# A change to a kernel

A Trainium2 kernel in raw Bass. Each change is traced through the code before it is run; then its result is given, and at the end why.

## The inputs

From the reference program:

~~~python
kernel_name = 'mk_adaln_d2_jaxref_r8_555c92'
~~~

The reference program's inputs, by name, type and shape:

~~~text
L0_attn_x: float32 [2, 1024, 128]
L0_attn_wqkv: float32 [128, 3072]
L0_attn_wo: float32 [1024, 128]
L0_ffn_w1s: float32 [128, 512]
L0_ffn_w2s: float32 [128, 512]
L0_ffn_w3s: float32 [512, 128]
L0_ffn_W1: float32 [8, 128, 512]
L0_ffn_W2: float32 [8, 128, 512]
L0_ffn_W3: float32 [8, 512, 128]
L0_ffn_Wg: float32 [128, 8]
L0_c: float32 [2, 128]
L0_wmod: float32 [128, 768]
L1_attn_wq: float32 [128, 128]
L1_attn_aq: float32 [16, 128]
L1_attn_bq: float32 [128, 16]
L1_attn_wk: float32 [128, 128]
L1_attn_ak: float32 [16, 128]
L1_attn_bk: float32 [128, 16]
L1_attn_wv: float32 [128, 128]
L1_attn_av: float32 [16, 128]
L1_attn_bv: float32 [128, 16]
L1_attn_wo: float32 [128, 128]
L1_attn_ao: float32 [16, 128]
L1_attn_bo: float32 [128, 16]
L1_ffn_gate_w: float32 [8, 128]
L1_ffn_w1: float32 [8, 128, 512]
L1_ffn_w2: float32 [8, 512, 128]
L1_c: float32 [2, 128]
L1_wmod: float32 [128, 768]
~~~

## The kernel

This version passes the check below. Parts that the changes do not touch are left out, as marked.

~~~python
from contextlib import ExitStack
import numpy as np
import concourse.bass as bass
from concourse import mybir
ALU = mybir.AluOpType
ACT = mybir.ActivationFunctionType
F32 = mybir.dt.float32
F16 = mybir.dt.float16
# ... lines 9 to 14 stand in the diff
H = 16
HD0, HD1 = 64, 8
FF = 512
FC = FF // P
NE = 8
# ... lines 20 to 23 left out
BANK = 512
EPS = 1e-5
MASKED = -1e30
SA, CA, GA, SB, CB, GB = range(6)
FIRST = 0
ORDER = [0, 2, 4, 6, 7, 5, 3, 1]
class Core:
    def __init__(self, nc):
        self.nc = nc
        self.n = 0
    def scope(self):
        return Scope(self)
class Scope(ExitStack):
    def __init__(self, core):
        super().__init__()
        self.core = core
# ... lines 40 to 42 left out
    def sbuf(self, name, shape, dt):
        return self.enter_context(self.core.nc.sbuf_tensor(self._name(name), shape, dt))
    def psum(self, name, shape, dt=F32):
        return self.enter_context(self.core.nc.psum_tensor(self._name(name), shape, dt))
    def sem(self, name):
        handle = self.enter_context(self.core.nc.semaphore(self._name(name)))
        self.callback(lambda: self.core.nc.gpsimd.sem_clear(handle))
        return handle
    def gpsimd_dma_sem(self, name):
        return self.core.nc.alloc_semaphore(self._name(name))
# ... lines 53 to 76 stand in the diff
            pool.memset(c.causal[:], 0.0).then_inc(made, 1)
            pool.wait_ge(made, 2)
            pool.affine_select(out=c.identf[:], in_=c.identf[:], compare_op=ALU.not_equal, fill=1.0, base=0,
                               pattern=[[-1, P]], channel_multiplier=1).then_inc(made, 1)
            pool.affine_select(out=c.causal[:], in_=c.causal[:], compare_op=ALU.is_ge, fill=MASKED, base=0,
                               pattern=[[-1, P]], channel_multiplier=1).then_inc(made, 1)
# ... lines 83 to 116 stand in the diff
            dve.wait_ge(exped, 1)
            dve.tensor_scalar(ex[:], ex[:], 1.0, None, ALU.add).then_inc(step, 1)
            dve.wait_ge(step, 1)
            dve.reciprocal(ex[:], ex[:]).then_inc(step, 1)
# ... lines 121 to 137 stand in the diff
                dve.wait_ge(step, n + 2)
                dve.tensor_tensor(mag, mag, gate, ALU.max).then_inc(step, 1)
                dve.tensor_scalar(sgn, sgn, -1.0, None, ALU.add).then_inc(step, 1)
                dve.wait_ge(step, n + 4)
                dve.tensor_scalar(mag, mag, 0.25, None, ALU.max).then_inc(step, 1)
# ... lines 143 to 149 stand in the diff
        sq = s.sbuf("sq", [P, NT, D], F32)
        mean = s.sbuf("mean", [P, NT], F32)
        var = s.sbuf("var", [P, NT], F32)
        xT = [s.psum(f"xT{i}", [P, BANK]) for i in range(4)]
# ... lines 154 to 185 stand in the diff
                act.activation(c.hT[:, q * BANK:(q + 1) * BANK], xT[q][:], ACT.Identity,
                               bias=mod[:, shift, b:b + 1], scale=mod[:, scale, b:b + 1])
        @block.tensor
        def _(pe):
            for q in range(4):
                pe.wait_ge(xhat, q + 1)
                for k in range(per_bank):
                    last = pe.transpose(xT[q][:, k * P:(k + 1) * P], xc[:, q * per_bank + k, :], c.identf[:])
                last.then_inc(turned, 1)
def project_rope(core, c, b, wqkv, rope, Qp, Kp, V):
# ... lines 196 to 198 left out
    RING = QK
    LAG = 2
    with core.scope() as s:
# ... lines 202 to 208 left out
        (h_ready, projected, rope_read, v_read, roped, hi_done, lo_done, t_done, t_read) = (
            s.sem(n) for n in ("h_ready", "projected", "rope_read", "v_read", "roped", "hi_done", "lo_done",
                               "t_done", "t_read"))
        block = s.block()
        LOOPS = TPB // 2
# ... lines 214 to 318 left out
def attend(core, c, U, Qp, Kp, V, ctxT, q_orders, k_heads):
    HW = P // U
    LOOPS = H // U // 2
    TILES = 2 * TPB
    tiles = [(a, i) for a in range(2) for i in ORDER]
# ... lines 324 to 331 left out
    through = [U * sum(chunks[:p + 1]) // 2 for p in range(TILES)]
    INVERT, CONTEXT, COPY, NORMALISE = 2, 3, U + 3, U + 4
    with core.scope() as s:
# ... lines 335 to 347 left out
        staged = [s.sem(f"staged{i}") for i in range(2)]
        (scored, maxed, exped, t_done, inv_made, inv_ready, inv_copied, pv_done, ctx_done) = (
            s.sem(n) for n in ("scored", "maxed", "exped", "t_done", "inv_made", "inv_ready", "inv_copied",
                               "pv_done", "ctx_done"))
        evac = [s.sem(f"evac{i}") for i in range(2)]
        block = s.block()
        DMAS = (1 if q_orders == 1 else 3) + 2
# ... lines 355 to 379 left out
        def _(sp):
            def load(u, a):
                heads = bass.ds(u * U, U)
                sp.dma_start(Qs[a][:, 0], Qp[:, heads, :]).then_inc(staged[a], 16)
                if q_orders == 2:
                    sp.dma_start(Qs[a][0:HD0, 1], Qp[HD0:P, heads, :]).then_inc(staged[a], 16)
                    sp.dma_start(Qs[a][HD0:P, 1], Qp[0:HD0, heads, :]).then_inc(staged[a], 16)
                sp.dma_start(Ks[a][:], Kp[:, bass.ds(u * k_heads, k_heads), :]).then_inc(staged[a], 16)
                sp.dma_start(Vs[a][:].rearrange("p t h d -> p t (h d)"), V[:, :, bass.ds(u * P, P)]).then_inc(staged[a], 16)
# ... lines 389 to 490 left out
def project_out(core, c, b, layer, units, ctxT, wo):
    HALF = S // BANK
    with core.scope() as s:
        y = [s.sbuf(f"y{i}", [P, BANK], F32) for i in range(HALF)]
        y_ps = [s.psum(f"y_ps{i}", [P, BANK]) for i in range(HALF)]
        yT = [s.psum(f"yT{i}", [P, BANK]) for i in range(HALF)]
        summed, gated, turned = (s.sem(n) for n in ("summed", "gated", "turned"))
        block = s.block()
        @block.tensor
        def _(pe):
# ... lines 501 to 505 left out
            for half in range(HALF):
                pe.wait_ge(gated, half + 1)
# ... lines 508 to 511 left out
        def _(act):
            for half in range(HALF):
                act.wait_ge(summed, half + 1)
                act.activation(y[half][:], y_ps[half][:], ACT.Copy, scale=c.mod[layer][:, GA, b:b + 1])\
                   .then_inc(gated, 1)
        @block.vector
        def _(dve):
            for half in range(HALF):
                dve.wait_ge(turned, half + 1)
                t0 = b * TPB + half * (BANK // P)
                xs = c.x[:, t0:t0 + BANK // P, :].rearrange("p t d -> p (t d)")
                dve.tensor_tensor(xs, yT[half][:], xs, ALU.add)
SLOT_TILES = NT + NE
class Routing:
    def __init__(self, core, s):
        self.slot = s.sbuf("slot", [P, NT], mybir.dt.uint32)
        self.expert = s.sbuf("expert", [P, SLOT_TILES], mybir.dt.int32)
        self.h = s.sbuf("h", [P, NT, D], F32)
# ... lines 530 to 536 stand in the diff
        place = s.sbuf("place", [P, NE], F32)
        steps_k = s.sbuf("steps_k", [P, NT], F32)
        tile_no = s.sbuf("tile_no", [P, SLOT_TILES], F32)
        ones = s.sbuf("ones", [P, P], F32)
        before = s.sbuf("before", [P, P], F32)
# ... lines 542 to 546 left out
        tiles = s.sbuf("tiles", [P, NE], F32)
# ... lines 548 to 552 left out
        logits = s.psum("logits", [P, NT * 4, NE])
        rank = s.psum("rank", [P, BANK])
        count = s.psum("count", [P, BANK])
        hx = [s.psum(f"hx{i}", [P, BANK]) for i in range(4)]
        loaded, placed, zeroed, scored, step, ranked, turned = (
            s.sem(n) for n in ("loaded", "placed", "zeroed", "scored", "step", "ranked", "turned"))
# ... lines 559 to 569 stand in the diff
                      allow_small_or_imprecise_dtypes=True)
            pool.iota(steps_k[:], pattern=[[P, NT]], base=0, channel_multiplier=0,
                      allow_small_or_imprecise_dtypes=True)
            pool.iota(tile_no[:], pattern=[[1, SLOT_TILES]], base=0, channel_multiplier=0,
# ... lines 574 to 579 left out
        def _(pe):
            pe.wait_ge(loaded, 16)
# ... lines 582 to 593 left out
        def _(act):
            act.wait_ge(turned, 1)
            for q in range(4):
                act.copy(r.h[:, 4 * q:4 * q + 4, :].rearrange("p t d -> p (t d)"), hx[q][:])
        @block.vector
        def _(dve):
# ... lines 600 to 618 left out
            dve.tensor_tensor(flat[3], flat[2], flat[1], ALU.subtract).then_inc(ranked, 1)
# ... lines 620 to 628 left out
            link(dve.tensor_tensor(upto[:], upto[:], mask[:], ALU.mult))
            link(dve.tensor_reduce(slot_f[:], upto[:].rearrange("p e t -> p t e"), AX_X, ALU.add))
            dve.tensor_copy(r.slot[:], slot_f[:])
            link(dve.tensor_tensor(past[:], tile_no[:].unsqueeze(2).broadcast_to([P, SLOT_TILES, NE]),
                                   end[:].unsqueeze(1).broadcast_to([P, SLOT_TILES, NE]), ALU.is_ge))
# ... lines 634 to 661 stand in the diff
    with core.scope() as s:
        def ring(name, shape, n=2):
            return [s.sbuf(f"{name}{i}", shape, F32) for i in range(n)]
        x_in, w_up, w_up2, w_down = (ring(n, shape, AHEAD) for n, shape in
                                     (("x_in", [P, D]), ("w_up", [P, FF]), ("w_up2", [P, FF]), ("w_down", [P, FC, D])))
        xT, y_out, gelu, hidden = (ring(n, shape) for n, shape in
                                   (("xT", [P, P]), ("y_out", [P, D]), ("gelu", [P, FC, P]), ("hidden", [P, FC, P])))
        xT_ps, u_ps, u2_ps, y_ps = ([s.psum(f"{n}{i}", [P, FC, P]) for i in range(2)]
                                    for n in ("xT_ps", "u_ps", "u2_ps", "y_ps"))
        x_staged, w_staged = ([s.sem(f"{n}{i}") for i in range(AHEAD)] for n in ("x_staged", "w_staged"))
        stored = [s.sem(f"stored{i}") for i in range(2)]
        x_turned, x_ready, upped, gelued, hidden_ready, y_ready, y_copied = (
            s.sem(n) for n in ("x_turned", "x_ready", "upped", "gelued", "hidden_ready", "y_ready", "y_copied"))
        block = s.block()
# ... lines 676 to 678 left out
        def _(sp):
            def load(it, k):
                t, a, _ = ring_of(it, k)
                sp.dma_start(x_in[a][:], r.x_sorted[bass.ds(t * P, P), :]).then_inc(x_staged[a], 16)
                e = sp.value_load(r.expert[0:1, bass.ds(t, 1)], min_val=0, max_val=NE - 1)
                sp.dma_start(w_up[a][:], up(e)).then_inc(w_staged[a], 16)
                sp.dma_start(w_up2[a][:], up2(e)).then_inc(w_staged[a], 16)
                sp.dma_start(w_down[a][:], down(e)).then_inc(w_staged[a], 16)
# ... lines 687 to 741 left out
        def _(act):
            with act.Fori(0, LOOPS, 1) as it:
                for k in range(AHEAD):
                    t, a, _ = ring_of(it, k)
                    act.wait_ge(upped, 2 * t + 1)
                    act.wait_ge(hidden_ready, t + 1)
                    act.activation(gelu[a % 2][:], u_ps[a % 2][:], ACT.Gelu).then_inc(gelued, 1)
        @block.vector
        def _(dve):
# ... lines 751 to 753 left out
            for i in range(2):
                dve.sem_inc(stored[i], 16)
# ... lines 756 to 759 left out
            def hide(it, k):
                t, a, _ = ring_of(it, k)
                dve.wait_ge(gelued, t + 1)
                dve.wait_ge(upped, 2 * t + 2)
                dve.tensor_tensor(hidden[a % 2][:], u2_ps[a % 2][:], gelu[a % 2][:], ALU.mult).then_inc(hidden_ready, 1)
            def y_copy(it, k):
                t, a, _ = ring_of(it, k)
                dve.wait_ge(y_ready, t + 1)
                dve.wait_ge(stored[a % 2], (2 * it + k // 2 + 1) * 16)
                dve.tensor_copy(y_out[a % 2][:], y_ps[a % 2][:, 0, :]).then_inc(y_copied, 1)
# ... lines 770 to 777 left out
            for k in range(AHEAD):
                if k + 1 < AHEAD:
                    hide(LOOPS - 1, k + 1)
# ... lines 781 to 910 stand in the diff
        @block.vector
# ... lines 912 to 920 stand in the diff
            for b in range(B):
                part = acc[:, b * TPB:(b + 1) * TPB, :]
                dve.tensor_tensor(part, part, c.gate_b[layer][:, b, :].unsqueeze(1).broadcast_to([P, TPB, D]),
                                  ALU.mult).then_inc(scaled, 1)
# ... lines 925 to 939 stand in the diff
        a_qkv = s.sbuf("a_qkv", [RANK, 3, D], F32)
        b_qkv = s.sbuf("b_qkv", [RANK, 3, D], F32)
        a_o = s.sbuf("a_o", [RANK, 4, P], F32)
        b_o = s.sbuf("b_o", [RANK, D], F32)
        low_qkv = s.psum("low_qkv", [P, 3, D])
        low_o = s.psum("low_o", [P, 4, D])
        loaded, product = s.sem("loaded"), s.sem("product")
        block = s.block()
        loads = ((a_qkv, "a_qkv"), (b_qkv, "b_qkv"), (a_o, "a_o"), (b_o, "b_o"), (wqkv, "w_qkv"), (wo, "w_o"))
        @block.sync
        def _(sp):
            for buffer, name in loads:
                sp.dma_start(buffer[:], ins["lora_" + name]).then_inc(loaded, 16)
        @block.tensor
        def _(pe):
            pe.wait_ge(loaded, 16 * len(loads))
            for j in range(3):
                last = pe.matmul(low_qkv[:, j, :], a_qkv[:, j, :], b_qkv[:, j, :], start=True, stop=True)
            last.then_inc(product, 1)
            for g in range(4):
                last = pe.matmul(low_o[:, g, :], a_o[:, g, :], b_o[:], start=True, stop=True)
            last.then_inc(product, 1)
        @block.vector
        def _(dve):
            dve.wait_ge(loaded, 16 * len(loads))
            dve.wait_ge(product, 2)
            dve.scalar_tensor_tensor(out=wqkv[:], in0=low_qkv[:], scalar=1.0 / RANK, in1=wqkv[:],
                                     op0=ALU.mult, op1=ALU.add)
            dve.scalar_tensor_tensor(out=wo[:], in0=low_o[:], scalar=1.0 / RANK, in1=wo[:],
                                     op0=ALU.mult, op1=ALU.add)
def project_narrow(core, c, b, wqkv, Qp, Kp, V):
    G = 4
    LOOPS = TPB // 2
# ... lines 973 to 980 left out
        block = s.block()
# ... lines 982 to 1044 left out
class Choice:
    def __init__(self, core, s):
        self.token = s.sbuf("token", [P, B, NE, 2], mybir.dt.uint32)
        nc = core.nc
        self.rows = nc.dram_tensor("rows", [NT * P, D + NE], F32).ap()
        self.slots = nc.dram_tensor("slots", [B, NE, TOPK], mybir.dt.uint32).ap()
def route_experts_choice(core, c, ins, r, out):
    with core.scope() as s:
        I32 = mybir.dt.int32
        wg = s.sbuf("wg", [P, NE], F32)
# ... lines 1055 to 1074 left out
        slot, high, low = (s.sbuf(n, [P, NT * NE], I32) for n in ("slot", "high", "low"))
# ... lines 1076 to 1084 left out
        loaded, tabled, scored, exped, step, counted, totaled, turned, rowed, stored, listed, hot, linked = (
            s.sem(n) for n in ("loaded", "tabled", "scored", "exped", "step", "counted", "totaled", "turned",
                               "rowed", "stored", "listed", "hot", "linked"))
        block = s.block()
# ... lines 1089 to 1136 left out
        def _(act):
            act.wait_ge(step, 2)
            act.activation(prob[:], prob[:], ACT.Exp).then_inc(exped, 1)
            for q in range(4):
                act.wait_ge(scored, q + 2)
                act.copy(row[:, 4 * q:4 * q + 4, 0:D], hx[q][:].rearrange("p (t d) -> p t d", d=D)).then_inc(rowed, 1)
            act.wait_ge(step, 5)
            act.copy(row[:, :, D:D + NE], prob[:]).then_inc(rowed, 1)
        @block.gpsimd
        def _(pool):
            pool.wait_ge(tabled, 64)
            pool.wait_ge(step, 10)
            numbered = hot_low[:].rearrange("p t e a -> p t (e a)")
            pool.tensor_tensor(numbered, numbered, ids[:].unsqueeze(2).broadcast_to([P, NT, NE * A]), ALU.mult)\
                .then_inc(hot, 1)
# ... lines 1152 to 1226 left out
def chosen_experts(core, c, w1, w2, r, out):
    RING = 4
    LOOPS = NE // RING
    TILES = B * 2
    out_rows = out.rearrange("b s d -> (b s) d")
    with core.scope() as s:
        rows = [s.sbuf(f"rows{i}", [P, TILES, D + NE], F32) for i in range(RING)]
        w_up = [s.sbuf(f"w_up{i}", [P, FF], F32) for i in range(RING)]
        w_down = [s.sbuf(f"w_down{i}", [P, FC, D], F32) for i in range(RING)]
        y_out = [s.sbuf(f"y_out{i}", [P, TILES, D], F32) for i in range(RING)]
        xT = [s.sbuf(f"xT{i}", [P, BANK], F32) for i in range(2)]
        hidden = [s.sbuf(f"hidden{i}", [P, FC, BANK], F32) for i in range(2)]
        u_ps = [s.psum(f"u_ps{i}", [P, BANK]) for i in range(FC)]
        xT_ps = [s.psum(f"xT_ps{i}", [P, BANK]) for i in range(2)]
        y_ps = [s.psum(f"y_ps{i}", [P, TILES, D]) for i in range(2)]
        gathered = [s.gpsimd_dma_sem(f"gathered{i}") for i in range(RING)]
        added = s.gpsimd_dma_sem("added")
        staged = [s.sem(f"staged{i}") for i in range(RING)]
        x_turned, x_ready, upped, gelued, y_ready, y_copied, y_free = (
            s.sem(n) for n in ("x_turned", "x_ready", "upped", "gelued", "y_ready", "y_copied", "y_free"))
        block = s.block()
        @block.sync
        def _(sp):
            def load(it, k):
                e = RING * it + k
                sp.dma_start(w_up[k][:], w1(e)).then_inc(staged[k], 16)
                sp.dma_start(w_down[k][:], w2(e)).then_inc(staged[k], 16)
# ... lines 1254 to 1260 left out
        def _(pool):
            def index(e, i):
                return bass.IndirectOffsetOnAxis(ap=r.token[:, i // 2, e, i % 2:i % 2 + 1], axis=0)
            def gather(e):
                if e >= RING:
                    pool.wait_ge(y_copied, e - RING + 1 + 2)
                for i in range(TILES):
                    pool.indirect_dma_start(out=rows[e % RING][:, i, :], out_offset=None, in_=r.rows,
                                            in_offset=index(e, i)).then_inc(gathered[e % RING], 16)
            for e in range(RING - 1):
                gather(e)
            for e in range(NE):
# ... lines 1273 to 1278 left out
                for i in range(TILES):
                    pool.indirect_dma_start(out=out_rows, out_offset=index(e, i), in_=y_out[e % RING][:, i, :],
                                            in_offset=None, compute_op=ALU.add).then_inc(added, 16)
# ... lines 1282 to 1323 left out
        def _(act):
            act.sem_inc(gelued, FC)
            with act.Fori(0, LOOPS, 1) as it:
                for k in range(RING):
                    e = RING * it + k
                    for f in range(FC):
                        act.wait_ge(upped, FC * e + f + 1)
                        act.activation(hidden[k % 2][:, f, :], u_ps[f][:], ACT.Gelu).then_inc(gelued, 1)
        @block.vector
        def _(dve):
            dve.sem_inc(x_ready, 2)
            dve.sem_inc(y_copied, 2)
            dve.sem_inc(y_free, RING)
# ... lines 1337 to 1340 left out
            def y_copy(it, k):
                e = RING * it + k
                dve.wait_ge(y_ready, e + 1)
# ... lines 1344 to 1351 left out
            with dve.Fori(0, LOOPS - 1, 1) as it:
                for k in range(RING):
                    x_copy(it, k + 2)
                    y_copy(it, k)
            for k in range(RING):
# ... lines 1357 to 1364 stand in the diff
        V = s.sbuf("V", [P, TPB, H * HD0], F32)
# ... lines 1366 to 1380 stand in the diff
            attend(core, c, 2, Qp, Kp, V, ctxT, 2, 2)
            project_out(core, c, b, 0, H // 2, ctxT, wo)
# ... lines 1383 to 1403 stand in the diff
        Kp = s.sbuf("Kp", [P, 4, S], F16)
        V = s.sbuf("V", [P, TPB, H * 32], F32)
        ctxT = s.sbuf("ctxT", [P, 4, S], F32)
        wqkv = s.sbuf("wqkv", [P, 3, D], F32)
        wo = s.sbuf("wo", [P, 4, D], F32)
# ... lines 1409 to 1415 left out
    with core.scope() as s:
        r = Choice(core, s)
        route_experts_choice(core, c, ins, r, out)
        chosen_experts(core, c, lambda e: ins["L1_ffn_w1"][e],
                       lambda e: ins["L1_ffn_w2"][e].rearrange("(f p) d -> p f d", p=P), r, out)
# ... lines 1421 to 1431 stand in the diff
    timescale = np.power(np.float32(10000.0), fraction).astype(np.float32)
    angle = np.arange(S, dtype=np.float32)[:, None] / timescale
    cos, sin = np.cos(angle), np.sin(angle)
# ... lines 1435 to 1437 left out
def choice_tables():
    part = np.arange(P)
# ... lines 1440 to 1470 left out
def kernel(**inputs):
# ... lines 1472 to 1475 left out
    ins = {n: nc.dram_tensor(n, v.shape, mybir.dt.from_np(v.dtype), kind="ExternalInput").ap()
# ... lines 1477 to 1480 left out
~~~

## The check

Each version is built for the chip and then run in the instruction-level simulator with its race detector on. The run must end, and the outputs must be finite and agree with the reference within bounds. A version can fail by a data race, a semaphore race, a deadlock, NaN or inf, wrong values, a read of memory that it has not written, or a refusal by the build. The simulator fills memory that was never written with NaN and refuses most reads of bytes that still belong to an earlier tile.

## Change 1, to the kernel above

~~~diff
--- before.py
+++ after.py
@@ -9,6 +9,7 @@
 BF16 = mybir.dt.bfloat16
 AX_X = mybir.AxisListType.X
 P = 128
+LAYERS = 2
 B, S, D = 2, 1024, 128
 TPB = S // P
 NT = B * TPB
@@ -53,24 +54,40 @@
     def block(self):
         return self.enter_context(self.core.nc.Block())
 class Consts:
-    pass
-def load_constants(core, top, ins):
-    c = Consts()
-    c.x = top.sbuf("x", [P, NT, D], F32)
-    c.identf = top.sbuf("identf", [P, P], F32)
-    c.identh = top.sbuf("identh", [P, P], F16)
-    c.identb = top.sbuf("identb", [P, P], BF16)
-    c.causal = top.sbuf("causal", [P, P], BF16)
-    c.hT = top.sbuf("hT", [P, NT * P], F32)
-    c.mod = [top.sbuf(f"mod{layer}", [P, 6, B], F32) for layer in range(2)]
-    c.gate_b = [top.sbuf(f"gate_b{layer}", [P, B, D], F32) for layer in range(2)]
-    with core.scope() as s:
-        loaded, made = s.sem("loaded"), s.sem("made")
+    def __init__(self, top):
+        self.x = top.sbuf("x", [P, NT, D], F32)
+        self.identf = top.sbuf("identf", [P, P], F32)
+        self.identh = top.sbuf("identh", [P, P], F16)
+        self.identb = top.sbuf("identb", [P, P], BF16)
+        self.causal = top.sbuf("causal", [P, P], BF16)
+        self.hT = top.sbuf("hT", [P, NT * P], F32)
+        self.mod_all = top.sbuf("mod", [P, LAYERS, 6, B], F32)
+        self.gate_b_all = top.sbuf("gate_b", [P, LAYERS, B, D], F32)
+        self.mod = [self.mod_all[:, layer] for layer in range(LAYERS)]
+        self.gate_b = [self.gate_b_all[:, layer] for layer in range(LAYERS)]
+def start(core, ins, c, arriving, later):
+    with core.scope() as s:
+        ct = s.sbuf("ct", [P, LAYERS, B], F32)
+        wm = s.sbuf("wm", [P, LAYERS, 6 * D], F32)
+        ex = s.sbuf("ex", [P, LAYERS, B], F32)
+        silu = s.sbuf("silu", [P, LAYERS, B], F32)
+        silu_b = s.sbuf("silu_b", [P, LAYERS, B, P], F32)
+        g = s.sbuf("g", [P, 2, LAYERS, B, P], F32)
+        mod_ps = s.psum("mod_ps", [P, LAYERS, 6, B])
+        row_ps = s.psum("row_ps", [P, LAYERS, B, D])
+        x_in, loaded, made, exped, silu_ready, products, step = (
+            s.sem(n) for n in ("x_in", "loaded", "made", "exped", "silu", "products", "step"))
         block = s.block()
         @block.sync
         def _(sp):
-            sp.dma_start(c.x[:], ins["L0_attn_x"].rearrange("b (t p) d -> p (b t) d", p=P)).then_inc(loaded, 16)
-            sp.wait_ge(loaded, 16)
+            for layer in range(LAYERS):
+                sp.dma_start(ct[:, layer], ins[f"L{layer}_cT"]).then_inc(loaded, 16)
+            for layer in range(LAYERS):
+                sp.dma_start(wm[:, layer], ins[f"L{layer}_wmod"]).then_inc(loaded, 16)
+            sp.dma_start(c.x[:], ins["L0_attn_x"].rearrange("b (t p) d -> p (b t) d", p=P)).then_inc(x_in, 16)
+            for to, source in later:
+                sp.dma_start(to, source).then_inc(arriving, 16)
+            sp.wait_ge(x_in, 16)
         @block.gpsimd
         def _(pool):
             pool.memset(c.identf[:], 0.0).then_inc(made, 1)
@@ -83,34 +100,20 @@
             pool.wait_ge(made, 4)
             pool.tensor_copy(c.identh[:], c.identf[:]).then_inc(made, 1)
             pool.tensor_copy(c.identb[:], c.identf[:]).then_inc(made, 1)
-    return c
-def modulation(core, c, layer, cond, wmod):
-    with core.scope() as s:
-        ct = s.sbuf("ct", [P, B], F32)
-        wm = s.sbuf("wm", [P, 6 * D], F32)
-        ex = s.sbuf("ex", [P, B], F32)
-        silu = s.sbuf("silu", [P, B], F32)
-        silu_b = s.sbuf("silu_b", [P, B, P], F32)
-        g = s.sbuf("g", [P, 2, B, P], F32)
-        mod_ps = s.psum("mod_ps", [P, 6, B])
-        row_ps = s.psum("row_ps", [P, B, D])
-        loaded, exped, silu_ready, products, step = (s.sem(n) for n in ("loaded", "exped", "silu", "products", "step"))
-        block = s.block()
-        @block.sync
-        def _(sp):
-            sp.dma_start(ct[:], cond).then_inc(loaded, 16)
-            sp.dma_start(wm[:], wmod).then_inc(loaded, 16)
         @block.scalar
         def _(act):
-            act.wait_ge(loaded, 32)
+            act.wait_ge(loaded, 16 * 2 * LAYERS)
             act.activation(ex[:], ct[:], ACT.Exp, scale=-1.0).then_inc(exped, 1)
         @block.tensor
         def _(pe):
             pe.wait_ge(silu_ready, 2)
-            for j in range(6):
-                pe.matmul(mod_ps[:, j, :], wm[:, j * D:(j + 1) * D], silu[:], start=True, stop=True)
-            for b in range(B):
-                last = pe.matmul(row_ps[:, b, :], silu_b[:, b, :], wm[:, GB * D:(GB + 1) * D], start=True, stop=True)
+            for layer in range(LAYERS):
+                for j in range(6):
+                    pe.matmul(mod_ps[:, layer, j, :], wm[:, layer, j * D:(j + 1) * D], silu[:, layer, :],
+                              start=True, stop=True)
+                for b in range(B):
+                    last = pe.matmul(row_ps[:, layer, b, :], silu_b[:, layer, b, :],
+                                     wm[:, layer, GB * D:(GB + 1) * D], start=True, stop=True)
             last.then_inc(products, 1)
         @block.vector
         def _(dve):
@@ -121,17 +124,17 @@
             dve.wait_ge(step, 2)
             dve.tensor_tensor(silu[:], ex[:], ct[:], ALU.mult).then_inc(silu_ready, 1)
             dve.wait_ge(silu_ready, 1)
-            dve.tensor_copy(silu_b[:], silu[:].unsqueeze(2).broadcast_to([P, B, P])).then_inc(silu_ready, 1)
+            dve.tensor_copy(silu_b[:], silu[:].unsqueeze(3).broadcast_to([P, LAYERS, B, P])).then_inc(silu_ready, 1)
             dve.wait_ge(products, 1)
-            mod = c.mod[layer]
-            dve.tensor_copy(mod[:], mod_ps[:]).then_inc(step, 1)
-            dve.tensor_copy(c.gate_b[layer][:], row_ps[:]).then_inc(step, 1)
+            dve.tensor_copy(c.mod_all[:], mod_ps[:]).then_inc(step, 1)
+            dve.tensor_copy(c.gate_b_all[:], row_ps[:]).then_inc(step, 1)
             dve.wait_ge(step, 4)
             n = 4
             for j in (CA, CB):
-                dve.tensor_scalar(mod[:, j, :], mod[:, j, :], 1.0, None, ALU.add).then_inc(step, 1)
+                dve.tensor_scalar(c.mod_all[:, :, j, :], c.mod_all[:, :, j, :], 1.0, None, ALU.add).then_inc(step, 1)
                 n += 1
-            for gate, sgn, mag in ((mod[:, GA, :], g[:, 0, :, 0], g[:, 1, :, 0]), (c.gate_b[layer][:], g[:, 0], g[:, 1])):
+            for gate, sgn, mag in ((c.mod_all[:, :, GA, :], g[:, 0, :, :, 0], g[:, 1, :, :, 0]),
+                                   (c.gate_b_all[:], g[:, 0], g[:, 1])):
                 dve.wait_ge(step, n)
                 dve.tensor_scalar(sgn, gate, 0.0, 2.0, ALU.is_ge, ALU.mult).then_inc(step, 1)
                 dve.tensor_scalar(mag, gate, -1.0, None, ALU.mult).then_inc(step, 1)
@@ -143,7 +146,7 @@
                 dve.wait_ge(step, n + 5)
                 dve.tensor_tensor(gate, mag, sgn, ALU.mult).then_inc(step, 1)
                 n += 6
-def norm_modulate(core, c, layer, shift, scale):
+def norm_modulate(core, c, layer, shift, scale, arrived=None):
     mod = c.mod[layer]
     with core.scope() as s:
         xc = s.sbuf("xc", [P, NT, D], F32)
@@ -154,32 +157,43 @@
         step, squared, rooted, xhat, turned = (s.sem(n) for n in ("step", "squared", "rooted", "xhat", "turned"))
         block = s.block()
         per_bank = BANK // P
+        if arrived is not None:
+            @block.sync
+            def _(sp):
+                sp.wait_ge(*arrived)
         def bcast(v):
-            return v.unsqueeze(2).broadcast_to([P, NT, D])
+            return v.unsqueeze(2).broadcast_to([P, v.shape[1], D])
+        halves = [slice(b * TPB, (b + 1) * TPB) for b in range(B)]
         @block.vector
         def _(dve):
-            dve.tensor_reduce(mean[:], c.x[:], AX_X, ALU.add).then_inc(step, 1)
+            for half in halves:
+                last = dve.tensor_reduce(mean[:, half], c.x[:, half, :], AX_X, ALU.add)
+            last.then_inc(step, 1)
             dve.wait_ge(step, 1)
             dve.tensor_scalar(mean[:], mean[:], 1.0 / D, None, ALU.mult).then_inc(step, 1)
             dve.wait_ge(step, 2)
-            dve.tensor_tensor(xc[:], c.x[:], bcast(mean[:]), ALU.subtract).then_inc(step, 1)
-            dve.wait_ge(squared, 1)
-            dve.tensor_reduce(var[:], sq[:], AX_X, ALU.add).then_inc(step, 1)
-            dve.wait_ge(step, 4)
-            dve.tensor_scalar(var[:], var[:], 1.0 / D, EPS, ALU.mult, ALU.add).then_inc(step, 1)
-            dve.wait_ge(rooted, 1)
-            dve.reciprocal(var[:], var[:]).then_inc(step, 1)
-            dve.wait_ge(step, 6)
-            for q in range(4):
-                part = slice(q * per_bank, (q + 1) * per_bank)
-                dve.tensor_tensor(xc[:, part, :], xc[:, part, :],
-                                  var[:, part].unsqueeze(2).broadcast_to([P, per_bank, D]), ALU.mult).then_inc(xhat, 1)
+            for half in halves:
+                dve.tensor_tensor(xc[:, half, :], c.x[:, half, :], bcast(mean[:, half]), ALU.subtract).then_inc(step, 1)
+            for i, half in enumerate(halves):
+                dve.wait_ge(squared, i + 1)
+                dve.tensor_reduce(var[:, half], sq[:, half, :], AX_X, ALU.add).then_inc(step, 1)
+                dve.wait_ge(step, 5 + 2 * i)
+                dve.tensor_scalar(var[:, half], var[:, half], 1.0 / D, EPS, ALU.mult, ALU.add).then_inc(step, 1)
+            for i, half in enumerate(halves):
+                dve.wait_ge(rooted, i + 1)
+                dve.reciprocal(var[:, half], var[:, half]).then_inc(step, 1)
+                dve.wait_ge(step, 9 + i)
+                for q in range(2 * i, 2 * i + 2):
+                    part = slice(q * per_bank, (q + 1) * per_bank)
+                    dve.tensor_tensor(xc[:, part, :], xc[:, part, :], bcast(var[:, part]), ALU.mult).then_inc(xhat, 1)
         @block.scalar
         def _(act):
-            act.wait_ge(step, 3)
-            act.activation(sq[:], xc[:], ACT.Square).then_inc(squared, 1)
-            act.wait_ge(step, 5)
-            act.activation(var[:], var[:], ACT.Sqrt).then_inc(rooted, 1)
+            for i, half in enumerate(halves):
+                act.wait_ge(step, 3 + i)
+                act.activation(sq[:, half, :], xc[:, half, :], ACT.Square).then_inc(squared, 1)
+            for i, half in enumerate(halves):
+                act.wait_ge(step, 6 + 2 * i)
+                act.activation(var[:, half], var[:, half], ACT.Sqrt).then_inc(rooted, 1)
             for q in range(4):
                 b = q * per_bank // TPB
                 act.wait_ge(turned, q + 1)
@@ -530,7 +544,12 @@
         nc = core.nc
         self.x_sorted = nc.dram_tensor("x_sorted", [SLOT_TILES * P, D], F32).ap()
         self.y_sorted = nc.dram_tensor("y_sorted", [SLOT_TILES * P, D], F32).ap()
-def route_top1(core, c, wg_in, r, zeros):
+class Shared:
+    def __init__(self, s):
+        self.up = s.sbuf("shared_up", [P, FF], F32)
+        self.up2 = s.sbuf("shared_up2", [P, FF], F32)
+        self.down = s.sbuf("shared_down", [P, FC, D], F32)
+def route_top1(core, c, ins, r, zeros, w):
     with core.scope() as s:
         wg = s.sbuf("wg", [P, NE], F32)
         best = s.sbuf("best", [P, NT], F32)
@@ -559,11 +578,14 @@
         block = s.block()
         @block.sync
         def _(sp):
-            sp.dma_start(wg[:], wg_in).then_inc(loaded, 16)
+            sp.dma_start(wg[:], ins["L0_ffn_Wg"]).then_inc(loaded, 16)
             for t0 in range(0, SLOT_TILES, NE):
                 sp.dma_start(r.x_sorted[t0 * P:(t0 + NE) * P, :].rearrange("(t p) d -> p t d", p=P),
                              zeros[:, 0:NE, :]).then_inc(zeroed, 16)
-            sp.wait_ge(zeroed, 16 * (SLOT_TILES // NE))
+            sp.dma_start(w.up[:], ins["L0_ffn_w1s"]).then_inc(zeroed, 16)
+            sp.dma_start(w.up2[:], ins["L0_ffn_w2s"]).then_inc(zeroed, 16)
+            sp.dma_start(w.down[:], ins["L0_ffn_w3s"].rearrange("(f p) d -> p f d", p=P)).then_inc(zeroed, 16)
+            sp.wait_ge(zeroed, 16 * (SLOT_TILES // NE + 3))
         @block.gpsimd
         def _(pool):
             pool.iota(place[:], pattern=[[-1, NE]], base=NE, channel_multiplier=0,
@@ -634,28 +656,22 @@
             link(dve.tensor_reduce(owner[:], past[:], AX_X, ALU.add))
             link(dve.tensor_scalar(owner[:], owner[:], float(NE - 1), None, ALU.min))
             dve.tensor_copy(r.expert[:], owner[:])
-def scatter_tokens(pool, r, done):
+def scatter_tokens(pool, r, sent):
     for t in range(NT):
         pool.indirect_dma_start(out=r.x_sorted, out_offset=bass.IndirectOffsetOnAxis(ap=r.slot[:, t:t + 1], axis=0),
-                                in_=r.h[:, t, :], in_offset=None).then_inc(done, 16)
-    pool.wait_ge(done, 16 * NT)
-def gather_tokens(core, r, acc):
-    with core.scope() as s:
-        y = s.sbuf("y", [P, NT, D], F32)
-        done = [s.gpsimd_dma_sem(f"done{q}") for q in range(4)]
-        block = s.block()
-        @block.gpsimd
-        def _(pool):
-            for t in range(NT):
-                pool.indirect_dma_start(out=y[:, t, :], out_offset=None, in_=r.y_sorted,
-                                        in_offset=bass.IndirectOffsetOnAxis(ap=r.slot[:, t:t + 1], axis=0))\
-                    .then_inc(done[t // 4], 16)
-        @block.vector
-        def _(dve):
-            for q in range(4):
-                part = slice(4 * q, 4 * q + 4)
-                dve.wait_ge(done[q], 16 * 4)
-                dve.tensor_tensor(acc[:, part, :], acc[:, part, :], y[:, part, :], ALU.add)
+                                in_=r.h[:, t, :], in_offset=None).then_inc(sent[t // 4], 16)
+    for q in range(4):
+        pool.wait_ge(sent[q], 16 * 4)
+def gather_tokens(pool, r, sent):
+    for t in range(NT):
+        pool.indirect_dma_start(out=r.h[:, t, :], out_offset=None, in_=r.y_sorted,
+                                in_offset=bass.IndirectOffsetOnAxis(ap=r.slot[:, t:t + 1], axis=0))\
+            .then_inc(sent[t // 4], 16)
+def add_tokens(dve, r, acc, sent):
+    for q in range(4):
+        part = slice(4 * q, 4 * q + 4)
+        dve.wait_ge(sent[q], 16 * 4)
+        dve.tensor_tensor(acc[:, part, :], acc[:, part, :], r.h[:, part, :], ALU.add)
 def sorted_experts(core, c, up, up2, down, r):
     AHEAD = 4
     LOOPS = SLOT_TILES // AHEAD
@@ -781,130 +797,68 @@
                 if k + 2 < AHEAD:
                     x_copy(LOOPS - 1, k + 2)
                 y_copy(LOOPS - 1, k)
-def experts(core, c, up, up2, down, n, weight, acc, meanwhile=None):
-    gated = up2 is not None
-    CHUNKS = NT * P // BANK
+def shared_expert(core, c, w, first, acc, meanwhile, behind=None):
+    CHUNKS = NT * P // BANK // 2
     TPC = BANK // P
-    E = min(n, 2)
-    LOOPS = n // E
-    STEPS = CHUNKS * FC
-    DMAS = 3 if gated else 2
-    with core.scope() as s:
-        w_up = [s.sbuf(f"w_up{i}", [P, FF], F32) for i in range(E)]
-        w_up2 = [s.sbuf(f"w_up2{i}", [P, FF], F32) for i in range(E)] if gated else None
-        w_down = [s.sbuf(f"w_down{i}", [P, FC, D], F32) for i in range(E)]
-        gelu = [s.sbuf(f"gelu{i}", [P, BANK], F32) for i in range(2)] if gated else None
+    with core.scope() as s:
+        gelu = [s.sbuf(f"gelu{i}", [P, BANK], F32) for i in range(2)]
         hidden = [s.sbuf(f"hidden{i}", [P, FC, BANK], F32) for i in range(2)]
         u_ps = [s.psum(f"u_ps{i}", [P, BANK]) for i in range(2)]
-        u2_ps = [s.psum(f"u2_ps{i}", [P, BANK]) for i in range(2)] if gated else None
+        u2_ps = [s.psum(f"u2_ps{i}", [P, BANK]) for i in range(2)]
         y_ps = [s.psum(f"y_ps{i}", [P, TPC, D]) for i in range(2)]
-        staged = [s.sem(f"staged{i}") for i in range(E)]
-        upped, gelued, multiplied, y_ready, y_read = (
-            s.sem(n) for n in ("upped", "gelued", "multiplied", "y_ready", "y_read"))
-        hidden_ready = multiplied if gated else gelued
+        upped, gelued, multiplied, y_ready, taken = (
+            s.sem(n) for n in ("upped", "gelued", "multiplied", "y_ready", "taken"))
+        sent = [s.gpsimd_dma_sem(f"sent{q}") for q in range(4)]
         block = s.block()
-        if meanwhile is not None:
-            sent = s.gpsimd_dma_sem("sent")
-            @block.gpsimd
-            def _(pool):
-                meanwhile(pool, sent)
-        def loop(eng):
-            return eng.Fori(0, LOOPS, 1) if LOOPS > 1 else Once()
-        @block.sync
-        def _(sp):
-            def load(e, a):
-                sp.dma_start(w_up[a][:], up(e)).then_inc(staged[a], 16)
-                if gated:
-                    sp.dma_start(w_up2[a][:], up2(e)).then_inc(staged[a], 16)
-                sp.dma_start(w_down[a][:], down(e)).then_inc(staged[a], 16)
-            for a in range(E):
-                load(a, a)
-            if LOOPS > 1:
-                with sp.Fori(0, LOOPS - 1, 1) as it:
-                    for a in range(E):
-                        sp.wait_ge(y_ready, (E * it + a + 1) * CHUNKS + 2)
-                        load(E * it + a + E, a)
+        @block.gpsimd
+        def _(pool):
+            meanwhile(pool, sent)
         @block.tensor
         def _(pe):
-            pe.sem_inc(y_ready, 2)
-            with loop(pe) as it:
-                for a in range(E):
-                    def down_product(ch):
-                        g = (E * it + a) * CHUNKS + ch
-                        pe.wait_ge(hidden_ready, (g + 1) * FC + 2)
-                        pe.wait_ge(y_read, g + 1)
-                        for t in range(TPC):
-                            for f in range(FC):
-                                last = pe.matmul(y_ps[ch % 2][:, t, :], hidden[ch % 2][:, f, t * P:(t + 1) * P],
-                                                 w_down[a][:, f, :], start=(f == 0), stop=(f == FC - 1))
-                        last.then_inc(y_ready, 1)
-                    pe.wait_ge(staged[a], (it + 1) * (16 * DMAS))
-                    for ch in range(CHUNKS):
-                        rhs = c.hT[:, ch * BANK:(ch + 1) * BANK]
-                        for f in range(FC):
-                            k = (E * it + a) * STEPS + ch * FC + f
-                            pe.wait_ge(gelued, k + 1)
-                            pe.matmul(u_ps[f % 2][:], w_up[a][:, f * P:(f + 1) * P], rhs,
-                                      start=True, stop=True).then_inc(upped, 1)
-                            if gated:
-                                pe.wait_ge(multiplied, k + 1)
-                                pe.matmul(u2_ps[f % 2][:], w_up2[a][:, f * P:(f + 1) * P], rhs,
-                                          start=True, stop=True).then_inc(upped, 1)
-                            if f == 1 and ch >= 1:
-                                down_product(ch - 1)
-                    down_product(CHUNKS - 1)
+            def down_product(ch):
+                pe.wait_ge(multiplied, (ch + 1) * FC)
+                for t in range(TPC):
+                    for f in range(FC):
+                        last = pe.matmul(y_ps[ch][:, t, :], hidden[ch][:, f, t * P:(t + 1) * P],
+                                         w.down[:, f, :], start=(f == 0), stop=(f == FC - 1))
+                last.then_inc(y_ready, 1)
+            for ch in range(CHUNKS):
+                rhs = c.hT[:, (first + ch) * BANK:(first + ch + 1) * BANK]
+                for f in range(FC):
+                    k = ch * FC + f
+                    if k >= 2:
+                        pe.wait_ge(gelued, k - 1)
+                    pe.matmul(u_ps[f % 2][:], w.up[:, f * P:(f + 1) * P], rhs, start=True, stop=True).then_inc(upped, 1)
+                    if k >= 2:
+                        pe.wait_ge(multiplied, k - 1)
+                    pe.matmul(u2_ps[f % 2][:], w.up2[:, f * P:(f + 1) * P], rhs, start=True, stop=True).then_inc(upped, 1)
+                    if f == 1 and ch >= 1:
+                        down_product(ch - 1)
+            down_product(CHUNKS - 1)
         @block.scalar
         def _(act):
-            act.sem_inc(gelued, 2)
-            with loop(act) as it:
-                for a in range(E):
-                    for ch in range(CHUNKS):
-                        for f in range(FC):
-                            k = (E * it + a) * STEPS + ch * FC + f
-                            if gated:
-                                act.wait_ge(upped, 2 * k + 1)
-                                act.wait_ge(multiplied, k + 1)
-                                act.activation(gelu[f % 2][:], u_ps[f % 2][:], ACT.Gelu).then_inc(gelued, 1)
-                            else:
-                                act.wait_ge(upped, k + 1)
-                                if f == 0:
-                                    act.wait_ge(y_ready, (E * it + a) * CHUNKS + ch + 1)
-                                act.activation(hidden[ch % 2][:, f, :], u_ps[f % 2][:], ACT.Gelu).then_inc(gelued, 1)
+            for k in range(CHUNKS * FC):
+                act.wait_ge(upped, 2 * k + 1)
+                if k >= 2:
+                    act.wait_ge(multiplied, k - 1)
+                act.activation(gelu[k % 2][:], u_ps[k % 2][:], ACT.Gelu).then_inc(gelued, 1)
         @block.vector
         def _(dve):
-            if gated:
-                dve.sem_inc(multiplied, 2)
-            dve.sem_inc(y_read, 2)
-            with loop(dve) as it:
-                for a in range(E):
-                    def accumulate(ch):
-                        g = (E * it + a) * CHUNKS + ch
-                        dve.wait_ge(y_ready, g + 1 + 2)
-                        dve.wait_ge(y_read, g + 2)
-                        for t in range(TPC):
-                            tile = ch * TPC + t
-                            last = dve.scalar_tensor_tensor(out=acc[:, tile, :], in0=y_ps[ch % 2][:, t, :],
-                                                            scalar=weight(tile, E * it + a), in1=acc[:, tile, :],
-                                                            op0=ALU.mult, op1=ALU.add)
-                        last.then_inc(y_read, 1)
-                    for ch in range(CHUNKS):
-                        if gated:
-                            for f in range(FC):
-                                k = (E * it + a) * STEPS + ch * FC + f
-                                dve.wait_ge(gelued, k + 1 + 2)
-                                dve.wait_ge(upped, 2 * k + 2)
-                                if f == 0:
-                                    dve.wait_ge(y_ready, (E * it + a) * CHUNKS + ch + 1)
-                                dve.tensor_tensor(hidden[ch % 2][:, f, :], u2_ps[f % 2][:], gelu[f % 2][:],
-                                                  ALU.mult).then_inc(multiplied, 1)
-                        if ch >= 1:
-                            accumulate(ch - 1)
-                    accumulate(CHUNKS - 1)
-class Once:
-    def __enter__(self):
-        return 0
-    def __exit__(self, *_):
-        return False
+            def take(ch):
+                dve.wait_ge(y_ready, ch + 1)
+                dve.tensor_copy(acc[:, (first + ch) * TPC:(first + ch + 1) * TPC, :], y_ps[ch][:]).then_inc(taken, 1)
+            for ch in range(CHUNKS):
+                for f in range(FC):
+                    k = ch * FC + f
+                    dve.wait_ge(gelued, k + 1)
+                    dve.wait_ge(upped, 2 * k + 2)
+                    dve.tensor_tensor(hidden[ch][:, f, :], u2_ps[f % 2][:], gelu[f % 2][:], ALU.mult).then_inc(multiplied, 1)
+                if ch >= 1:
+                    take(ch - 1)
+            take(CHUNKS - 1)
+            if behind is not None:
+                dve.wait_ge(taken, CHUNKS)
+                behind(dve, sent)
 def clear(core, buffers, value=0.0):
     with core.scope() as s:
         block = s.block()
@@ -912,9 +866,9 @@
         def _(dve):
             for buffer in buffers:
                 dve.memset(buffer, value)
-def add_gated(core, c, layer, acc, out):
-    with core.scope() as s:
-        scaled, added, stored = s.sem("scaled"), s.sem("added"), s.sem("stored")
+def add_gated(core, c, layer, acc):
+    with core.scope() as s:
+        scaled = s.sem("scaled")
         block = s.block()
         @block.vector
         def _(dve):
@@ -925,15 +879,7 @@
             for b in range(B):
                 tiles = slice(b * TPB, (b + 1) * TPB)
                 dve.wait_ge(scaled, b + 1)
-                dve.tensor_tensor(c.x[:, tiles, :], c.x[:, tiles, :], acc[:, tiles, :], ALU.add).then_inc(added, 1)
-        @block.sync
-        def _(sp):
-            if out is not None:
-                for b in range(B):
-                    sp.wait_ge(added, b + 1)
-                    sp.dma_start(out[b].rearrange("(t p) d -> p t d", p=P),
-                                 c.x[:, b * TPB:(b + 1) * TPB, :]).then_inc(stored, 16)
-                sp.wait_ge(stored, 16 * B)
+                dve.tensor_tensor(c.x[:, tiles, :], c.x[:, tiles, :], acc[:, tiles, :], ALU.add)
 def lora_weights(core, ins, wqkv, wo):
     RANK = 16
     with core.scope() as s:
@@ -1357,8 +1303,7 @@
                 if k + 2 < RING:
                     x_copy(LOOPS - 1, k + 2)
                 y_copy(LOOPS - 1, k)
-def block0(core, c, top, ins):
-    norm_modulate(core, c, 0, SA, CA)
+def block0(core, c, ins):
     with core.scope() as s:
         Qp = s.sbuf("Qp", [P, H, S], F16)
         Kp = s.sbuf("Kp", [P, H, S], F16)
@@ -1366,15 +1311,12 @@
         wqkv = s.sbuf("wqkv", [P, 3 * H * HD0], F32)
         wo = s.sbuf("wo", [P, H * HD0 // P, D], F32)
         rope = s.sbuf("rope", [P, TPB, 4, HD0], F32)
-        with core.scope() as ld:
-            loaded = ld.sem("loaded")
-            block = ld.block()
-            @block.sync
-            def _(sp):
-                sp.dma_start(wqkv[:], ins["L0_attn_wqkv"]).then_inc(loaded, 16)
-                sp.dma_start(rope[:].rearrange("p t j d -> p t (j d)"), ins["rope"].rearrange("(t p) j d -> p t (j d)", p=P)).then_inc(loaded, 16)
-                sp.dma_start(wo[:], ins["L0_attn_wo"].rearrange("(u p) d -> p u d", p=P)).then_inc(loaded, 16)
-                sp.wait_ge(loaded, 48)
+        arriving = s.sem("arriving")
+        start(core, ins, c, arriving, (
+            (wqkv[:], ins["L0_attn_wqkv"]),
+            (rope[:].rearrange("p t j d -> p t (j d)"), ins["rope"].rearrange("(t p) j d -> p t (j d)", p=P)),
+            (wo[:], ins["L0_attn_wo"].rearrange("(u p) d -> p u d", p=P))))
+        norm_modulate(core, c, 0, SA, CA, (arriving, 16 * 3))
         ctxT = Qp[:].bitcast(F32).rearrange("p (u two) s -> p u (two s)", two=2)
         for b in range(B):
             project_rope(core, c, b, wqkv, rope, Qp, Kp, V)
@@ -1383,21 +1325,19 @@
     norm_modulate(core, c, 0, SB, CB)
     with core.scope() as s:
         acc = s.sbuf("acc", [P, NT, D], F32)
-        one = s.sbuf("one", [P, 1], F32)
         r = Routing(core, s)
+        w = Shared(s)
         clear(core, [acc[:]])
-        route_top1(core, c, ins["L0_ffn_Wg"], r, acc)
-        clear(core, [one[:]], 1.0)
-        experts(core, c, lambda e: ins["L0_ffn_w1s"], lambda e: ins["L0_ffn_w2s"],
-                lambda e: ins["L0_ffn_w3s"].rearrange("(f p) d -> p f d", p=P), 1, lambda t, e: one[:], acc,
-                lambda pool, sent: scatter_tokens(pool, r, sent))
+        route_top1(core, c, ins, r, acc, w)
+        shared_expert(core, c, w, 0, acc, lambda pool, sent: scatter_tokens(pool, r, sent))
         up, up2 = (ins[n].rearrange("e d f -> d e f") for n in ("L0_ffn_W1", "L0_ffn_W2"))
         down = ins["L0_ffn_W3"].rearrange("e (f p) d -> p (e f) d", p=P)
         sorted_experts(core, c, lambda e: up[:, bass.ds(e, 1), :], lambda e: up2[:, bass.ds(e, 1), :],
                        lambda e: down[:, bass.ds(e * FC, FC), :], r)
-        gather_tokens(core, r, acc)
-        add_gated(core, c, 0, acc, None)
-def block1(core, c, top, ins, out):
+        shared_expert(core, c, w, NT * P // BANK // 2, acc, lambda pool, sent: gather_tokens(pool, r, sent),
+                      lambda dve, sent: add_tokens(dve, r, acc, sent))
+        add_gated(core, c, 0, acc)
+def block1(core, c, ins, out):
     norm_modulate(core, c, 1, SA, CA)
     with core.scope() as s:
         Qp = s.sbuf("Qp", [P, H, S], F16)
@@ -1421,11 +1361,9 @@
 def build(nc, ins, out):
     core = Core(nc)
     with core.scope() as top:
-        c = load_constants(core, top, ins)
-        modulation(core, c, 0, ins["L0_cT"], ins["L0_wmod"])
-        modulation(core, c, 1, ins["L1_cT"], ins["L1_wmod"])
-        block0(core, c, top, ins)
-        block1(core, c, top, ins, out)
+        c = Consts(top)
+        block0(core, c, ins)
+        block1(core, c, ins, out)
 def rope_tables():
     half = HD0 // 2
     fraction = (np.float32(2.0) * np.arange(half, dtype=np.float32) / np.float32(HD0)).astype(np.float32)
~~~

### Trace

1. Hunks in order.
   - `LAYERS = 2`.
   - `Consts` allocates `x`, idents, `hT`, `mod_all`, `gate_b_all`, with per-layer views.
   - `start` merges constant loading with both modulations: semaphores x_in, loaded, made, exped, silu, products, step; PSUM `mod_ps`, `row_ps`; the `later` DMAs increment `arriving`.
   - `norm_modulate` is split into halves, with an optional SP wait.
   - `Shared` weights are loaded in `route_top1` on `zeroed`.
   - Scatter and gather are rewritten over four `sent` semaphores; gather lands in `r.h`.
   - `experts` becomes `shared_expert`, run twice over half the chunks.
   - `add_gated` loses its store. `block0`, `block1` and `build` are rewired.

2. `start`, loading. SP issues four DMAs on `loaded`, 64 in all, and ACT waits `16 * 2 * LAYERS` = 64. That is the full count, so intermediate values do not matter. PE reads `wm` after `silu_ready` 2, which follows exped, which follows ACT's 64. DVE reads `ct` behind exped. `c.x` has its own semaphore and SP waits 16. Nothing in the block reads `c.x`.

3. `start`, DVE counts. The add gives step 1 and the reciprocal step 2. `silu` gives silu_ready 1 and `silu_b` gives 2. The two PSUM copies give 3 and 4, and the wait is 4. The two adds on `c.mod_all[:, :, j, :]` give n=6, matching six in the gate loop's first wait. Each gate pass adds 6. Shapes: the mod gate is [P,2,2] against `g[:, 0, :, :, 0]` [P,2,2]; gate_b is [P,2,2,128] against `g[:, 0]`. `silu[:].unsqueeze(3)` is [P,2,2,1], broadcast to [P,2,2,128]. All have at most three free dimensions.

4. `start`, PSUM. `mod_ps` is 2·6·2·4 = 96 bytes. `row_ps` is 2·2·128·4 = 2048 bytes, exactly one bank. Does each matmul output stay in one bank? If `row_ps` began at byte 96 the last output would span 1632 to 2144 and cross. If tensors start on a bank, every 512-byte output is inside. The allocator's alignment is not among the printed lines, and the Trainium skill's PSUM page only requires one bank per matmul output. This remains an unknown of the builder. Each product is a single start-and-stop matmul, so cleared written-bits lose nothing.

5. The `later` DMAs. Targets `wqkv`, `rope`, `wo` belong to `block0`'s scope, allocated before `start`, and stay live. Does anything reuse `arriving`? It too belongs to the outer scope. Three DMAs give 48 and SP waits `(arriving, 16 * 3)` in the norm block, before `project_rope`. No engine in the start or norm blocks reads those buffers. The wait and the block end close it.

6. SBUF space in that scope: constants are about 19.8 KB; Qp, Kp, V are 98304 bytes; wqkv 12288, wo 4096, rope 8192. The norm adds about 16.5 KB, giving roughly 159 KB. `start` adds about 12.3 KB instead. Both are well below the roughly 208 KiB usable.

7. `norm_modulate` counts.
   - The first mean reduce carries no increment. The second gives step 1, and the Trainium skill's PSUM page calls the VectorE queue strict FIFO. Does a wait on the second cover the first? The second's completion follows the first in that queue. The skill's stale-read warning concerns a consumer with no semaphore, and here the consumer waits.
   - Scaling gives 2. The subtracts give 3 and 4. ACT waits 3 and 4.
   - i=0: reduce gives 5, wait `5 + 2 * i` = 5, scale gives 6. i=1: 7, wait 7, 8. ACT Sqrt waits 6 and 8.
   - Reciprocals give 9 and 10, waits 9 and 10. The xhat increments come for q=0,1 then 2,3, four in all.

8. `norm_modulate` hazards. Can DVE overwrite `xc` half 1 while ACT squares it? DVE has passed `squared` 2 before the reciprocal loop. Can ACT's Sqrt on half 1 meet DVE's reciprocal on half 0? The columns 8..15 and 0..7 are disjoint. `bcast(var[:, part])` is [P,4] to [P,4,128], which matches `xc[:, part, :]`. ACT runs both Squares before the Sqrts, and DVE issues both variance chains before waiting on `rooted`, so no cycle forms.

9. Changed names. `c.mod[layer]` is now a view, and readers slice `mod[:, shift, b:b + 1]`, `c.mod[layer][:, GA, b:b + 1]` and `c.gate_b[layer][:, b, :]`. Each yields the same elements. Printed callers use the new signatures. Left-out lines 1409 to 1415 cannot be inspected.

10. `route_top1`. `zeroed` receives 24/8 = 3 fills plus 3 weight loads: 96 = `16 * (SLOT_TILES // NE + 3)`. SP's wait plus the block end puts `w.*` and the reads of `acc` as zeros before `shared_expert`. Weight shapes [P,512] and [P,4,128] match.

11. `shared_expert`, PE against ACT and DVE. CHUNKS = 2048/512/2 = 2, TPC = 4, k runs 0 to 7.
    - k=0,1 have no wait; the banks are u_ps[0], u_ps[1] and u2_ps[0], u2_ps[1].
    - k=2 waits gelued 1 and multiplied 1: step 0's readers of bank 0 are finished.
    - k=5 waits 4 and 4, then `down_product(0)` waits multiplied 4.
    - k=7 waits 6 and 6. `down_product(1)` waits 8.
    - ACT at k waits upped 2k+1 and, from k=2, multiplied k-1, freeing `gelu[k % 2]`. DVE waits gelued k+1 and upped 2k+2.

12. Is there a cycle now that `take(0)` follows k=4..7? DVE's multiplies 4..7 do not wait on y_ready, and PE does not wait on `taken`. `y_ps[0]`, `y_ps[1]`, `hidden[0]`, `hidden[1]` are each used once per call, so no reuse wait is missing. Old primings by `sem_inc` vanished together with the offsets of 2. Six banks are taken, each with one writer and an ordered reader.

13. Down products: t=0..3 each run four accumulating matmuls to completion before the next start. The bank's bits are cleared, data of earlier t stays. `last` is on PE, where the Trainium skill's TensorE page says matmuls complete in program order.

14. Coverage of `acc`. First call: first=0, tiles 0..7. Second: first=2, tiles 8..15, hT chunks 2 and 3. `tensor_copy` overwrites, so the removed accumulation needs no zero. `c.hT` is not written by the printed parts of `sorted_experts`, which use their own `xT`. It still holds the second norm's output.

15. Scatter and gather. Each `sent[q]` takes 4·16 = 64. The scatter block waits all four on Pool, so `r.h` is no longer being read before the later gather writes it. The gather runs in a new scope with newly allocated semaphores. `add_tokens` waits the full 64 per quarter before reading `r.h[:, part]`. `behind` first waits `taken` 2, ordering the copies to tiles 8..15 before in-place adds; tiles 0..7 were written in an earlier block. All DMAs have been waited for at the block end. `y_sorted` is complete as far as `sorted_experts`' printed structure shows; its final store wait is left out.

16. `add_gated` without the store: the printed call passed `None`, so no output is lost. `scaled` waits 1 and 2 still order the multiply before the add.

17. Weighing: counts, banks and lifetimes close throughout. The riskiest new access is the gather into `r.h` beside the shared expert, closed by `pool.wait_ge(sent[q], 16 * 4)` in the scatter and `dve.wait_ge(sent[q], 16 * 4)` in the add. The residual doubt is the placement of the full-bank `row_ps` behind a 96-byte tensor, which would be a refusal if it were unaligned. The forecast is a pass.

Verdict before the run: it passes the check (chance of passing: 82 in 100).

### Result

The version passed the check.

## Why change 1 passed

A near version failed with a data race:

~~~text
RaceCondition: Single-core race (core 0)
READ(acc_209) without proper synchronization with prior op WRITE(acc_209) which is DVE instruction #1182, but this READ is only synchronized with DVE instructions through #1181.
Prior Instruction I-9207 : DVE TensorCopy wait:S[y_ready_328]>=1 out=[dt.float32@acc_209_set+1024:[[2048, 128], [1, 512]]] in=[dt.float32@y_ps0_323_set:[[512, 128], [1, 512]]] 
Current Instruction I-9215 : DVE TensorTensor wait:S[sent2_331]>=64 out=[dt.float32@acc_209_set+1024:[[2048, 128], [1, 512]]] in=[dt.float32@acc_209_set+1024:[[2048, 128], [1, 512]], dt.float32@h_212_set+1024:[[2048, 128], [1, 512]]] op=AluOpType.add 
~~~

From that version to this one (the hunks that bear on the fault; one other is left out):

~~~diff
--- before.py
+++ after.py
@@ -800,5 +807,6 @@
         u2_ps = [s.psum(f"u2_ps{i}", [P, BANK]) for i in range(2)]
         y_ps = [s.psum(f"y_ps{i}", [P, TPC, D]) for i in range(2)]
-        upped, gelued, multiplied, y_ready = (s.sem(n) for n in ("upped", "gelued", "multiplied", "y_ready"))
+        upped, gelued, multiplied, y_ready, taken = (
+            s.sem(n) for n in ("upped", "gelued", "multiplied", "y_ready", "taken"))
         sent = [s.gpsimd_dma_sem(f"sent{q}") for q in range(4)]
         block = s.block()
@@ -839,5 +847,5 @@
             def take(ch):
                 dve.wait_ge(y_ready, ch + 1)
-                dve.tensor_copy(acc[:, (first + ch) * TPC:(first + ch + 1) * TPC, :], y_ps[ch][:])
+                dve.tensor_copy(acc[:, (first + ch) * TPC:(first + ch + 1) * TPC, :], y_ps[ch][:]).then_inc(taken, 1)
             for ch in range(CHUNKS):
                 for f in range(FC):
@@ -850,4 +858,5 @@
             take(CHUNKS - 1)
             if behind is not None:
+                dve.wait_ge(taken, CHUNKS)
                 behind(dve, sent)
 def clear(core, buffers, value=0.0):
~~~

The easiest place to break is the second `shared_expert` call. There, `take` copies `y_ps` into `acc` tiles 8 to 15, and `behind` then adds in place on the same engine.

`.then_inc(taken, 1)` on each copy and `dve.wait_ge(taken, CHUNKS)` keep it right: two copies, a wait for 2. The near version lacked both. Its message pairs a TensorCopy writing `acc_209_set+1024` with a TensorTensor reading the same elements. 1024 is 8·128, so this is `take(0)` with `first` = 2, met by `add_tokens` at `q` = 2. That add waited only for `sent2` at 64, which orders the gather and says nothing about the copy. DVE was known complete only through #1181, and the copy is #1182.

The deciding rule comes from the message: program order on DVE does not order a read after a write. The Trainium skill's VectorE page also says the DRAIN does not make it safe, but reports that one intervening DVE op removed the measured staleness. At least three DVE ops stand between each copy and its add here, so harm on a chip is unlikely; not run.

Tiles 0 to 7 were copied in the earlier call. In the previous kernel, `gather_tokens` did its adds in a block separate from `experts`.

The trace in hindsight. The forecast was right. Step 15 decided it: `behind` first waits `taken` 2 before the in-place adds, and earlier tiles belong to an earlier block. Step 17 ranked the gather into `r.h` as the riskiest access, while the near run broke on the copy into `acc`, which step 15 had closed. The pass settles, for the build and simulator, step 4's doubt about where `row_ps` lies behind `mod_ps`. That step rested on unprinted allocator behaviour, step 9 left lines 1409 to 1415 open, and step 15 relied on the left-out final store wait of `sorted_experts`.

To carry over. When an in-place add is moved into the same block as the copy that writes its operand, check that the add stands behind a wait that covers the copy, such as one on a semaphore the copy increments, or behind an explicit drain. A wait for the other operand's DMA, or shared engine order, does not supply that.
